# A change to a kernel

A Trainium2 kernel in raw Bass. Each change is traced through the code before it is run; then its result is given, and at the end why.

## The inputs

The reference program's inputs, by name, type and shape:

~~~text
x: float32 [32, 256, 256]
ctx_1024: float32 [32, 256, 256]
g_xattn: float32 [1]
g_ffn: float32 [1]
L0_xattn_Wq: float32 [256, 1024]
L0_xattn_Wkv: float32 [256, 2048]
L0_xattn_Wout: float32 [1024, 256]
L0_xattn_bout: float32 [256]
L0_ffn_ln1_g: float32 [256]
L0_ffn_ln1_b: float32 [256]
L0_ffn_w1: float32 [1024, 256]
L0_ffn_b1: float32 [1024]
L0_ffn_ln2_g: float32 [1024]
L0_ffn_ln2_b: float32 [1024]
L0_ffn_w2: float32 [256, 1024]
L0_ffn_b2: float32 [256]
~~~

## The kernel

This version passes the check below. Parts that the changes do not touch are left out, as marked.

~~~python
from contextlib import ExitStack
import concourse.bass as bass
from concourse import mybir
F32 = mybir.dt.float32
BF16 = mybir.dt.bfloat16
F16 = mybir.dt.float16
ALU = mybir.AluOpType
ACT = mybir.ActivationFunctionType
AX = mybir.AxisListType
P = 128
D = 256
H = 1024
KD = D // P
KH = H // P
T = 4
TOKENS = 32 * 256
S = TOKENS // (P * T)
LN_EPS = 1e-5
QEPS = 1e-5
QMAX = 127.0
ROUND = 1.5 * 2.0 ** 23
HALF = 1536.0
ROUND_H = ROUND + 0x6600
NPART = 3
NPROD = NPART * NPART
ROWS = 32
def wait(engine, sem, value):
    if isinstance(value, int) and value <= 0:
        return
    engine.wait_ge(sem, value)
class Step:
    def __init__(self, i, u):
        self.i, self.u = i, u
        self.own = u
        self.other = 1 - u
    def has(self, d):
        return not isinstance(self.i, int) or 0 <= 2 * self.i + self.u + d < S
    def count(self, per, d, extra=0, most=S):
        n = self.i * (2 * per) + (per * (self.u + d) + extra)
        return min(n, per * most) if isinstance(n, int) else n
    def pairs(self, d):
        return min(16 * (self.i + d // 2 + 1), 8 * S) if isinstance(self.i, int) \
            else self.i * 16 + 16 * (d // 2 + 1)
def block_kernel(nc, x, ctx_in, g_x, g_f, Wkv, Wout, bout, ln1_g, ln1_b, w1, b1, ln2_g, ln2_b, w2, b2,
# ... lines 45 to 48 left out
    parts_dram = nc.dram_tensor("split_vectors", (4, NPROD, H), BF16, kind="Internal").ap()
    stack = ExitStack()
    with stack:
        def sb(name, shape, dt=F32):
            return stack.enter_context(nc.sbuf_tensor(name, shape, dt))
        def sem(name):
            return stack.enter_context(nc.semaphore(name))
# ... lines 56 to 60 left out
        half_neg = sb("half_neg", [P, T])
# ... lines 62 to 73 left out
        g2_bc = sb("g2_bc", [P, H])
# ... lines 75 to 84 left out
        x1 = sb("x1", [P, 2, T, D])
        x1b = sb("x1b", [P, 2, T, D])
        res = sb("res", [P, 2, T, D])
        h1 = sb("h1", [P, T, D])
# ... lines 89 to 97 left out
        var1 = sb("var1", [P, T])
        rstd1 = sb("rstd1", [P, T])
        amax1 = sb("amax1", [P, T])
        amax1_inv = sb("amax1_inv", [P, T])
# ... lines 102 to 104 left out
        usq = sb("usq", [P, T])
        var2 = sb("var2", [P, T])
        rstd2 = sb("rstd2", [P, 2, T])
        stat = sb("stat", [P, T, 3])
        rest = sb("rest", [P, T, 3])
# ... lines 110 to 116 left out
        def lend(buffer, half, blocks):
            return buffer[:, 2 * half:2 * half + 2, :].rearrange("p t n -> p (t n)") \
                .rearrange("p (k n) -> p k n", k=blocks)
# ... lines 120 to 122 left out
        slot_a, slot_b, slot_c = [stack.enter_context(nc.psum_tensor(n, [P, 1024], F32))
                                  for n in ("slot_a", "slot_b", "slot_c")]
        bank_q = stack.enter_context(nc.psum_tensor("bank_q", [P, 512], F32))
        bank_f = stack.enter_context(nc.psum_tensor("bank_f", [P, 512], F32))
        def low_halves(rows_):
            return rows_.bitcast(F16).rearrange("p (n two) -> p n two", two=2)[:, :, 0]
        def second_bank(t):
            return (slot_a, slot_b)[t // 2][:, 512 * (t % 2):512 * (t % 2 + 1)].bitcast(F16)
# ... lines 131 to 147 left out
        attn_done, x1_done = sem("attn_done"), sem("x1_done")
        norm_steps, var1_done = sem("norm_steps"), sem("var1_done")
        rstd1_done = sem("rstd1_done")
        n1_done, h1_gain, h1_done = sem("n1_done"), sem("h1_gain"), sem("h1_done")
        q1_steps, q1_done = sem("q1_steps"), sem("q1_done")
        q1T_done, q1T_copied = sem("q1T_done"), sem("q1T_copied")
        hid_done, gelu_done = sem("hid_done"), sem("gelu_done")
        square_done, var2_done = sem("square_done"), sem("var2_done")
        rstd2_done, dev2_done = sem("rstd2_done"), sem("dev2_done")
        gain2_done, x1b_done = sem("gain2_done"), sem("x1b_done")
        corr_done, y_done, amax2_done = sem("corr_done"), sem("y_done"), sem("amax2_done")
        q2_steps, q2_done = sem("q2_steps"), sem("q2_done")
        q2T_done, q2T_copied = sem("q2T_done"), sem("q2T_copied")
        ffn_done, final_done = sem("ffn_done"), sem("final_done")
        split_steps = sem("split_steps")
        rows_done, rows_copied = sem("rows_done"), sem("rows_copied")
        def steps(engine, body):
            for step in range(-2, 4):
                body(Step(step // 2, step % 2), step)
            with engine.Fori(2, S // 2 - 1) as i:
                body(Step(i, 0))
                body(Step(i, 1))
            for step in range(S - 2, S + 2):
                body(Step(step // 2, step % 2), step)
        block = stack.enter_context(nc.Block())
        @block.sync
        def _(sp):
            def load(m, half, parity, released):
                wait(sp, ctxT_done, released * 2)
                sp.dma_start(c_in[:, parity, :], c_v[m].squeeze(0) if half else c_v[m]) \
                    .then_inc(c_loaded[parity], 16)
                wait(sp, x1_done, released * 2)
                sp.dma_start(x_in[:, parity, :], x_v[m].squeeze(0) if half else x_v[m]) \
                    .then_inc(x_loaded[parity], 16)
            def store(m, half, parity, finished):
                wait(sp, final_done, finished)
                sp.dma_start(o_v[m].squeeze(0) if half else o_v[m],
                             res[:, parity, :, :].rearrange("p t d -> p (t d)")) \
                    .then_inc(stored[parity], 16)
            sp.dma_start(wv_raw[:, :, :], Wkv[:, H:2 * H].rearrange("(k p) n -> p k n", p=P)) \
                .then_inc(wv_in, 16)
            load(0, False, 0, 0)
            sp.dma_start(w1_raw[:, :, :], w1.rearrange("(k p) n -> p k n", p=P)).then_inc(w1_in, 16)
            sp.dma_start(w2_raw[:, :, :], w2.rearrange("(k p) n -> p k n", p=P)).then_inc(w2_in, 16)
            load(1, False, 1, 0)
            for m in range(2, 5):
                load(m, False, m % 2, m - 1)
            with sp.Fori(0, S // 2 - 3) as j:
                for v in (0, 1):
                    load(bass.ds(j * 2 + (5 + v), 1), True, (5 + v) % 2, j * 2 + (4 + v))
                    store(bass.ds(j * 2 + v, 1), True, v, j * (2 * T) + T * (1 + v))
            load(S - 1, False, 1, S - 2)
            for m in range(S - 6, S):
                store(m, False, m % 2, T * (m + 1))
            for parity in (0, 1):
                sp.wait_ge(stored[parity], 16 * (S // 2))
        @block.gpsimd
        def _(pool):
            nc.gpsimd.memset(ident_f[:, :], 0.0).then_inc(consts, 1)
            nc.gpsimd.memset(vec[:, :], 0.0).then_inc(vec_zero, 1)
            nc.gpsimd.memset(ones_f[:, :], 1.0).then_inc(consts, 1)
            pool.wait_ge(consts, 2)
            nc.gpsimd.affine_select(out=ident_f[:, :], in_=ident_f[:, :], compare_op=ALU.not_equal,
                                    fill=1.0, base=0, pattern=[[-1, P]], channel_multiplier=1) \
                .then_inc(consts, 1)
            pool.wait_ge(consts, 3)
            nc.gpsimd.tensor_copy(ident_b[:, :], ident_f[:, :]).then_inc(consts, 1)
            nc.gpsimd.tensor_copy(ident_h[:, :], ident_f[:, :]).then_inc(consts, 1)
            nc.gpsimd.memset(ones_b[:, :], 1.0).then_inc(consts, 1)
            nc.gpsimd.memset(bout_rows[:, :], 0.0).then_inc(rows_zero, 1)
            nc.gpsimd.memset(half_neg[:, :], -0.5).then_inc(consts, 1)
            nc.gpsimd.memset(parts[:, :, :], 0.0).then_inc(consts, 1)
            nc.gpsimd.memset(stat[:, :, :], 0.0).then_inc(consts, 1)
            nc.gpsimd.memset(b1_rows[:, :, :].bitcast(F32), 0.0).then_inc(rows_zero, 1)
            nc.gpsimd.memset(ln2_rows[:, :, :].bitcast(F32), 0.0).then_inc(rows_zero, 1)
            pool.wait_ge(consts, 9)
            pool.wait_ge(bc_in, 64)
            def body(st, step=None):
                def gain(t):
                    wait(pool, q2T_done, st.count(T, -1))
                    wait(pool, gelu_done, st.count(T, 0, t + 1))
                    nc.gpsimd.tensor_tensor(y[:, st.own, t, :], u[:, t, :], g2_bc[:, :],
                                            ALU.mult).then_inc(gain2_done, 1)
                def gain_and_bias():
                    wait(pool, n1_done, st.count(1, 1, 1))
                    nc.gpsimd.tensor_tensor(
                        h1[:, :, :], h1[:, :, :], g1_bc[:, :].unsqueeze(1).to_broadcast([P, T, D]),
                        ALU.mult).then_inc(h1_gain, 1)
                    wait(pool, h1_gain, st.count(1, 1, 1))
                    nc.gpsimd.tensor_tensor(
                        h1[:, :, :], h1[:, :, :], bl1_bc[:, :].unsqueeze(1).to_broadcast([P, T, D]),
                        ALU.add).then_inc(h1_done, 1)
                def residual_and_bias(d, h):
                    parity = st.own if d == 0 else st.other
                    two = slice(2 * h, 2 * h + 2)
                    wait(pool, wfactors, 1)
                    wait(pool, x1_done, st.count(2, d, h + 1))
                    wait(pool, final_done, st.count(T, d - 2, 2 * h + 2))
                    nc.gpsimd.tensor_tensor(
                        x1b[:, parity, two, :], x1[:, parity, two, :],
                        b2_bc[:, :].unsqueeze(1).to_broadcast([P, 2, D]), ALU.add) \
                        .then_inc(x1b_done, 1)
                if st.has(1):
                    gain_and_bias()
                if st.has(0):
                    residual_and_bias(0, 1)
                    gain(0)
                    gain(1)
                    gain(2)
                    gain(3)
                    wait(pool, var2_done, st.count(1, 0, 1))
                    nc.gpsimd.tensor_tensor(rstd2[:, st.own, :], var2[:, :], half_neg[:, :],
                                            ALU.pow).then_inc(rstd2_done, 1)
                if st.has(2):
                    wait(pool, var1_done, st.count(1, 2, 1))
                    nc.gpsimd.tensor_tensor(rstd1[:, :], var1[:, :], half_neg[:, :], ALU.pow) \
                        .then_inc(rstd1_done, 1)
                if st.has(1):
                    residual_and_bias(1, 0)
            steps(pool, body)
        @block.scalar
        def _(act):
            act.dma_start(tg[:, 0:1], g_x.rearrange("(a n) -> a n", a=1).to_broadcast([P, 1])) \
                .then_inc(gates_in, 16)
            act.dma_start(tg[:, 1:2], g_f.rearrange("(a n) -> a n", a=1).to_broadcast([P, 1])) \
                .then_inc(gates_in, 16)
            act.wait_ge(vec_zero, 1)
            for n, v in enumerate((b1, ln2_g, ln2_b, bout)):
                act.dma_start(vec[n:n + 1, 0:v.shape[0]], v.rearrange("(a n) -> a n", a=1)) \
                    .then_inc(vec_in, 16)
            act.dma_start(wout_raw[:, :, :], Wout.rearrange("(k p) n -> p k n", p=P)) \
                .then_inc(wout_in, 16)
            for dst, v in ((g1_bc, ln1_g), (bl1_bc, ln1_b), (g2_bc, ln2_g), (b2_bc, b2)):
                act.dma_start(dst[:, :], v.rearrange("(a n) -> a n", a=1)
                              .to_broadcast([P, v.shape[0]])).then_inc(bc_in, 16)
# ... lines 283 to 303 left out
            def weight_copies(w, dst):
                for n, slot in enumerate((slot_a, slot_b)):
                    act.wait_ge(wT_done, 2 * w + n + 1)
                    nc.scalar.activation(dst[n], slot[:, :], ACT.Copy, bias=-ROUND) \
                        .then_inc(wT_copied, 1)
            def body(st, step=None):
                def gelu(t):
                    wait(act, hid_done, st.count(T, 0, t + 1))
                    wait(act, gain2_done, st.count(T, -1, t + 1))
                    if t == 0:
                        wait(act, var2_done, st.count(1, 0))
                    nc.scalar.activation(u[:, t, :], (slot_a, slot_b)[t % 2][:, :], ACT.Gelu,
                                         scale=d1[:, st.own, t:t + 1], accum_out=usum[:, t:t + 1]) \
                        .then_inc(gelu_done, 1)
                def square(t):
                    wait(act, gelu_done, st.count(T, 0, t + 1))
                    wait(act, square_done, st.count(T, 0, t - 1) if t else st.count(T, 0))
                    nc.scalar.activation(junk[:, t % 2, :], u[:, t, :], ACT.Square, scale=-float(H),
                                         bias=usum[:, t:t + 1], accum_out=usq[:, t:t + 1]) \
                        .then_inc(square_done, 1)
                def quantise(t):
                    wait(act, q2_steps, st.count(10, -1, 5 * (t // 2) + 5))
                    nc.scalar.activation(y[:, st.other, t, :], y[:, st.other, t, :], ACT.Copy,
                                         scale=s2[:, t:t + 1], bias=ROUND_H).then_inc(q2_done, 1)
                def take_turned(t):
                    wait(act, q2T_done, st.count(T, -1, t + 1))
                    wait(act, ffn_done, st.count(T, -1, t - 1))
                    nc.scalar.activation(q2T[:, t % 2, :], second_bank(t), ACT.Copy, bias=-HALF).then_inc(q2T_copied, 1)
                def take_context(h):
                    half = slice(512 * h, 512 * (h + 1))
                    wait(act, ctxT_done, st.count(2, 2, h + 1))
                    wait(act, attn_done, st.count(2, 1, h + 1))
                    nc.scalar.copy(ctxT[:, half], bank_q[:, :]).then_inc(ctxT_copied, 1)
                def take_first():
                    wait(act, q1T_done, st.count(1, 1, 1))
                    wait(act, hid_done, st.count(T, 1))
                    nc.scalar.activation(q1T[:, :], bank_q[:, :].bitcast(F16), ACT.Copy,
                                         bias=-HALF).then_inc(q1T_copied, 1)
                def take_statistics():
                    wait(act, rows_done, st.count(1, 1, 1, S + 1))
                    wait(act, corr_done, st.count(T, 0))
                    wait(act, hid_done, st.count(T, 1))
                    nc.scalar.copy(rows[:, :], slot_c[:, 0:P // 2].bitcast(BF16)) \
                        .then_inc(rows_copied, 1)
                if step == -1:
                    weight_copies(0, [w1T[:, k, :] for k in range(KD)])
                if step == 0:
                    weight_copies(1, [w2T[:, 4 * n:4 * n + 4, :].rearrange("p k d -> p (k d)")
                                      for n in range(2)])
                if st.has(0):
                    gelu(0)
                    gelu(1)
                if st.has(2):
                    take_context(0)
                if st.has(0):
                    square(0)
                    gelu(2)
                    square(1)
                    gelu(3)
                if st.has(2):
                    take_context(1)
                if st.has(0):
                    square(2)
                    square(3)
                if st.has(-1):
                    quantise(0)
                    quantise(1)
                    take_turned(0)
                    take_turned(1)
                    quantise(2)
                if st.has(1):
                    take_first()
                if st.has(1) or st.has(0):
                    take_statistics()
                if st.has(-1):
                    quantise(3)
                    take_turned(2)
                    take_turned(3)
            steps(act, body)
        @block.vector
        def _(dve):
            dve.wait_ge(vec_in, 64)
            nc.vector.tensor_copy(vec_parts[:, 0, :], vec[:, :]).then_inc(prep, 1)
            dve.wait_ge(prep, 1)
            nc.vector.tensor_tensor(vec_rest[:, :], vec[:, :], vec_parts[:, 0, :], ALU.subtract) \
                .then_inc(prep, 1)
            dve.wait_ge(prep, 2)
            nc.vector.tensor_copy(vec_parts[:, 1, :], vec_rest[:, :]).then_inc(prep, 1)
            dve.wait_ge(prep, 3)
            nc.vector.tensor_tensor(vec_rest[:, :], vec_rest[:, :], vec_parts[:, 1, :],
                                    ALU.subtract).then_inc(prep, 1)
# ... lines 395 to 400 left out
            def prepare_weights(w):
# ... lines 402 to 417 left out
                if w == 0:
                    nc.vector.tensor_scalar(deq1_inv[:, :], wscale[:, 0:1], QMAX, None, ALU.mult)
                    nc.vector.tensor_scalar(deq1[:, :], wmean[:, 0:1], 1.0 / QMAX, None, ALU.mult) \
                        .then_inc(prep, 1)
                else:
                    nc.vector.tensor_scalar(deq2[:, :], wmean[:, 1:2], tg[:, 1:2], 1.0 / QMAX,
                                            ALU.mult, ALU.mult).then_inc(wfactors, 1)
            def body(st, step=None):
                def split(n):
                    shape = [P, T, 3, NPART]
                    if n == 0:
                        wait(dve, dev2_done, st.count(1, 1))
                        wait(dve, q1_steps, st.count(4, 1, 4))
                        wait(dve, rows_done, st.count(1, 1, 0, S + 1))
                    else:
                        wait(dve, split_steps, st.count(5, 1, n, S + 1))
                    if n % 2 == 0:
                        value = (stat, rest, rest)[n // 2]
                        op = nc.vector.tensor_copy(
                            parts_q[:, :, :, 3 * (n // 2):3 * (n // 2) + 3],
                            value[:, :, :].unsqueeze(3).to_broadcast(shape))
                    else:
                        value = (stat, rest)[n // 2]
                        op = nc.vector.tensor_tensor(rest[:, :, :], value[:, :, :],
                                                     parts_q[:, :, :, 3 * (n // 2)], ALU.subtract)
                    op.then_inc(split_steps, 1)
                def normalise(t):
                    if t == 0:
                        wait(dve, rstd1_done, st.count(1, 2, 1))
                        wait(dve, q1_done, st.count(1, 1, 1))
                    op = nc.vector.tensor_scalar(h1[:, t, :], x1[:, st.own, t, :],
                                                 mean1[:, t:t + 1], rstd1[:, t:t + 1],
                                                 ALU.subtract, ALU.mult)
                    if t == T - 1:
                        op.then_inc(n1_done, 1)
                def ln2_row(t):
                    row = y[:, st.other, t, :]
                    wait(dve, corr_done, st.count(T, -1, t + 1))
                    wait(dve, gain2_done, st.count(T, -1, t + 1))
                    nc.vector.tensor_tensor(row, row, slot_c[:, :], ALU.add) \
                        .then_inc(y_done, 1)
                def ln2_max(t):
                    wait(dve, y_done, st.count(T, -1, t + 1))
                    nc.vector.tensor_reduce(amax2[:, t:t + 1], y[:, st.other, t, :], AX.X, ALU.max,
                                            apply_absolute_value=True).then_inc(amax2_done, 1)
                def final(d, pair):
                    parity = st.own if d == -2 else st.other
                    wait(dve, ffn_done, st.count(T, d, 2 * pair + 2))
                    wait(dve, x1b_done, st.count(2, d, pair + 1))
                    if pair == 0:
                        wait(dve, stored[parity],
                             st.pairs(-4) if d == -2 else st.pairs(-2 if st.u else -4))
                    for t in (2 * pair, 2 * pair + 1):
                        nc.vector.scalar_tensor_tensor(
                            out=res[:, parity, t, :], in0=bank_f[:, D * (t % 2):D * (t % 2 + 1)],
                            scalar=d2[:, t:t + 1], in1=x1b[:, parity, t, :], op0=ALU.mult,
                            op1=ALU.add).then_inc(final_done, 1)
                def residual(h):
                    wait(dve, attn_done, st.count(2, 2, h + 1))
                    if h == 0:
                        wait(dve, x_loaded[st.own], st.pairs(2))
                    wait(dve, x1b_done, st.count(2, 0, h + 1))
                    nc.vector.scalar_tensor_tensor(
                        out=x1[:, st.own, 2 * h:2 * h + 2, :].rearrange("p t d -> p (t d)"),
                        in0=bank_q[:, :], scalar=tg[:, 0:1],
                        in1=x_in[:, st.own, 512 * h:512 * (h + 1)], op0=ALU.mult, op1=ALU.add) \
                        .then_inc(x1_done, 1)
                def statistics(t):
                    if t % 2 == 0:
                        wait(dve, x1_done, st.count(2, 2, t // 2 + 1))
                    op = nc.vector.bn_stats(bn[:, t, :], x1[:, st.own, t, :])
                    if t == T - 1:
                        op.then_inc(norm_steps, 1)
                def join_statistics(n):
                    wait(dve, norm_steps, st.count(4, 2, n + 1))
                    if n == 0:
                        nc.vector.tensor_tensor(mean1[:, :], bn[:, :, 1], bn[:, :, 4], ALU.add)
                        nc.vector.tensor_tensor(gap1[:, :], bn[:, :, 1], bn[:, :, 4], ALU.subtract)
                        nc.vector.tensor_tensor(var1[:, :], bn[:, :, 2], bn[:, :, 5], ALU.add) \
                            .then_inc(norm_steps, 1)
                    elif n == 1:
                        nc.vector.tensor_scalar(mean1[:, :], mean1[:, :], 0.5, None, ALU.mult)
                        nc.vector.tensor_tensor(gap1[:, :], gap1[:, :], gap1[:, :], ALU.mult) \
                            .then_inc(norm_steps, 1)
                    elif n == 2:
                        nc.vector.scalar_tensor_tensor(
                            out=var1[:, :], in0=gap1[:, :], scalar=D / 4.0, in1=var1[:, :],
                            op0=ALU.mult, op1=ALU.add).then_inc(norm_steps, 1)
                    else:
                        nc.vector.tensor_scalar(var1[:, :], var1[:, :], (1.0 + LN_EPS) / D,
                                                LN_EPS * LN_EPS, ALU.mult, ALU.add) \
                            .then_inc(var1_done, 1)
                def second_scales(pair, n):
                    two = slice(2 * pair, 2 * pair + 2)
                    if n == 0:
                        wait(dve, amax2_done, st.count(T, -1, 2 * pair + 2))
                        wait(dve, rstd2_done, st.count(1, -1, 1))
                        nc.vector.tensor_tensor(amax2_g[:, two], amax2[:, two],
                                                rstd2[:, st.other, two], ALU.mult) \
                            .then_inc(q2_steps, 1)
                    elif n == 1:
                        wait(dve, q2_steps, st.count(10, -1, 5 * pair + 1))
                        nc.vector.tensor_scalar(amax2_g[:, two], amax2_g[:, two], QEPS, None,
                                                ALU.max).then_inc(q2_steps, 1)
                    elif n == 2:
                        wait(dve, q2_steps, st.count(10, -1, 5 * pair + 2))
                        nc.vector.reciprocal(amax2_inv[:, two], amax2_g[:, two]) \
                            .then_inc(q2_steps, 1)
                        nc.vector.tensor_scalar(d2[:, two], amax2_g[:, two], deq2[:, 0:1], None,
                                                ALU.mult).then_inc(q2_steps, 1)
                    else:
                        wait(dve, q2_steps, st.count(10, -1, 5 * pair + 4))
                        nc.vector.scalar_tensor_tensor(
                            out=s2[:, two], in0=amax2_inv[:, two], scalar=QMAX,
                            in1=rstd2[:, st.other, two], op0=ALU.mult, op1=ALU.mult) \
                            .then_inc(q2_steps, 1)
                def first_scales(n):
                    if n == 0:
                        wait(dve, h1_done, st.count(1, 1, 1))
                        nc.vector.tensor_reduce(amax1[:, :], h1[:, :, :], AX.X, ALU.max,
                                                apply_absolute_value=True).then_inc(q1_steps, 1)
                    elif n == 1:
                        wait(dve, q1_steps, st.count(4, 1, 1))
                        nc.vector.tensor_scalar(amax1[:, :], amax1[:, :], QEPS, None, ALU.max) \
                            .then_inc(q1_steps, 1)
                    elif n == 2:
                        wait(dve, q1_steps, st.count(4, 1, 2))
                        nc.vector.reciprocal(amax1_inv[:, :], amax1[:, :]).then_inc(q1_steps, 1)
                    else:
                        wait(dve, q1_steps, st.count(4, 1, 3))
                        wait(dve, gelu_done, st.count(T, 0))
                        nc.vector.tensor_scalar(s1[:, :], amax1_inv[:, :], QMAX, None, ALU.mult)
                        nc.vector.tensor_scalar(stat[:, :, 2], amax1_inv[:, :], deq1_inv[:, 0:1],
                                                None, ALU.mult)
                        nc.vector.tensor_scalar(d1[:, st.other, :], amax1[:, :], deq1[:, 0:1], None,
                                                ALU.mult).then_inc(q1_steps, 1)
                def quantise(t):
                    if t == 0:
                        wait(dve, q1_steps, st.count(4, 1, 4))
                        wait(dve, q1T_done, st.count(1, 1))
                    op = nc.vector.tensor_scalar(q1[:, t, :], h1[:, t, :], s1[:, t:t + 1],
                                                 ROUND_H, ALU.mult, ALU.add)
                    if t == T - 1:
                        op.then_inc(q1_done, 1)
                def variance():
                    wait(dve, square_done, st.count(T, 0, T))
                    wait(dve, split_steps, st.count(5, 0, 5, S + 1))
                    nc.vector.tensor_scalar(stat[:, :, 0], usum[:, :], -1.0 / H, None, ALU.mult)
                    nc.vector.tensor_scalar(var2[:, :], usq[:, :], 1.0 / float(H) ** 3, LN_EPS,
                                            ALU.mult, ALU.add).then_inc(var2_done, 1)
                def deviation():
                    wait(dve, rstd2_done, st.count(1, 0, 1))
                    nc.vector.tensor_tensor(stat[:, :, 1], var2[:, :], rstd2[:, st.own, :],
                                            ALU.mult).then_inc(dev2_done, 1)
                if step == -1:
                    prepare_weights(0)
                    dve.wait_ge(prep, 8)
                if step == 0:
                    prepare_weights(1)
                    dve.wait_ge(wfactors, 2)
                if step == -2:
                    dve.wait_ge(tanh_done, 1)
                if st.has(-1):
                    ln2_row(0)
                    ln2_max(0)
                    ln2_row(1)
                    ln2_max(1)
                if st.has(-2):
                    final(-2, 1)
                if st.has(2):
                    residual(0)
                for n in range(4):
                    if st.has(-1):
                        second_scales(0, n)
                    if st.has(2) and n < 2:
                        statistics(n)
                    if st.has(1) and n == 2:
                        first_scales(0)
                if st.has(-1):
                    ln2_row(2)
                if st.has(1):
                    first_scales(1)
                if st.has(-1):
                    ln2_max(2)
                if st.has(1):
                    first_scales(2)
                if st.has(-1):
                    ln2_row(3)
                if st.has(1):
                    first_scales(3)
                if st.has(2):
                    residual(1)
                if st.has(0):
                    variance()
                if st.has(-1):
                    ln2_max(3)
                for n in range(4):
                    if st.has(-1):
                        second_scales(1, n)
                    if st.has(2) and n < 2:
                        statistics(n + 2)
                if st.has(0):
                    deviation()
                for n in range(5):
                    if st.has(1) or st.has(0):
                        split(n)
                    if st.has(2) and n < 4:
                        join_statistics(n)
                    if st.has(1) and n < 4:
                        quantise(n)
                if st.has(-1):
                    final(-1, 0)
                if st.has(2):
                    for t in range(T):
                        normalise(t)
            steps(dve, body)
        @block.tensor
        def _(pe):
            pe.wait_ge(consts, 9)
            pe.wait_ge(wv_in, 16)
            for n, slot in enumerate((slot_a, slot_b)):
                for m in range(4):
                    for k in range(KD):
                        turned = nc.tensor.transpose(
                            slot[:, m * D + k * P:m * D + (k + 1) * P],
                            wv_raw[:, k, (4 * n + m) * P:(4 * n + m + 1) * P], ident_f[:, :])
                turned.then_inc(wv_turned, 1)
            pe.wait_ge(wout_in, 16)
            pe.wait_ge(wv_copied, 2)
            for k in range(KD):
# ... lines 648 to 665 left out
            def body(st, step=None):
                def turn_context(h):
                    if h == 0:
                        wait(pe, c_loaded[st.own], st.pairs(2))
                        wait(pe, q1T_copied, st.count(1, 1))
                        wait(pe, x1_done, st.count(2, 2))
                    else:
                        wait(pe, x1_done, st.count(2, 2, 1))
                    for b in range(T * KD // 2):
                        c = h * T * KD // 2 + b
                        turned = nc.tensor.transpose(bank_q[:, b * P:(b + 1) * P],
                                                     c_in[:, st.own, c * P:(c + 1) * P],
                                                     ident_f[:, :])
                    turned.then_inc(ctxT_done, 1)
                def attention(h):
                    wait(pe, ctxT_copied, st.count(2, 2, h + 1))
                    for t in (2 * h, 2 * h + 1):
                        acc = bank_q[:, (t % 2) * D:(t % 2 + 1) * D]
                        nc.tensor.matmul(acc, ones_b[:, :], bout_rows[:, :], start=True, stop=False)
                        for k in range(KD):
                            b = t * KD + k
                            product = nc.tensor.matmul(acc, ctxT[:, b * P:(b + 1) * P],
                                                       wvo[:, k, :], start=False,
                                                       stop=(k == KD - 1))
                    product.then_inc(attn_done, 1)
                def turn_statistics():
                    wait(pe, y_done, st.count(T, 0))
                    wait(pe, split_steps, st.count(5, 1, 5, S + 1))
                    nc.tensor.transpose(slot_c[:, 0:P // 2].bitcast(BF16),
                                        parts[:, :, :].rearrange("p t r -> p (t r)"),
                                        ident_b[:, :]).then_inc(rows_done, 1)
                def correction(d, t):
                    wait(pe, rows_copied, st.count(1, d + 1, 1, S + 1))
                    wait(pe, y_done, st.count(T, d, t))
                    for n in range(2):
                        terms = nc.tensor.matmul(slot_c[:, 512 * n:512 * (n + 1)], rows[:, :],
                                                 ln2_rows[:, t, 512 * n:512 * (n + 1)],
                                                 start=True, stop=True)
                    terms.then_inc(corr_done, 1)
                def hidden(t):
                    slot = (slot_a, slot_b)[t % 2]
                    if t == 0:
                        wait(pe, q1T_copied, st.count(1, 0, 1))
                        wait(pe, rows_copied, st.count(1, 0, 1, S + 1))
                        wait(pe, gelu_done, st.count(T, 0, -1))
                        wait(pe, q2T_copied, st.count(T, -1, -2))
                    elif t == 1:
                        wait(pe, gelu_done, st.count(T, 0))
                        wait(pe, q2T_copied, st.count(T, -1))
                    else:
                        wait(pe, gelu_done, st.count(T, 0, t - 1))
                    for n in range(2):
                        half = slice(512 * n, 512 * (n + 1))
                        nc.tensor.matmul(slot[:, half], rows[:, :], b1_rows[:, t, half],
                                         start=True, stop=False)
                        for k in range(KD):
                            product = nc.tensor.matmul(
                                slot[:, half], q1T[:, (t * KD + k) * P:(t * KD + k + 1) * P],
                                w1T[:, k, half], start=False, stop=(k == KD - 1))
                    product.then_inc(hid_done, 1)
                def turn_second(t):
                    wait(pe, gelu_done, st.count(T, 0, 3 + t // 2))
                    wait(pe, q2_done, st.count(T, -1, t + 1))
                    for k in range(KH):
                        turned = nc.tensor.transpose(
                            second_bank(t)[:, k * P:(k + 1) * P],
                            low_halves(y[:, st.other, t, k * P:(k + 1) * P]), ident_h[:, :])
                    turned.then_inc(q2T_done, 1)
                def second_product(d, t):
                    wait(pe, q2T_copied, st.count(T, d, t + 1))
                    if t % 2 == 0:
                        wait(pe, final_done, st.count(T, d, t))
                    for k in range(KH):
                        product = nc.tensor.matmul(bank_f[:, (t % 2) * D:(t % 2 + 1) * D],
                                                   q2T[:, t % 2, k * P:(k + 1) * P], w2T[:, k, :],
                                                   start=(k == 0), stop=(k == KH - 1))
                    product.then_inc(ffn_done, 1)
                def turn_first():
                    wait(pe, q1_done, st.count(1, 1, 1))
                    wait(pe, x1_done, st.count(2, 3))
                    for c in range(T * KD):
                        turned = nc.tensor.transpose(
                            bank_q[:, :].bitcast(F16)[:, c * P:(c + 1) * P],
                            low_halves(q1[:, c // KD, (c % KD) * P:(c % KD + 1) * P]),
                            ident_h[:, :])
                    turned.then_inc(q1T_done, 1)
                if step == -2:
                    pe.wait_ge(wvo_copied, 1)
                    pe.wait_ge(bout_in, 16)
                if step == -1:
                    turn_weights(0, lambda n, j: w1_raw[:, j, n * P:(n + 1) * P])
                if step == 0:
                    turn_weights(1, lambda n, j: w2_raw[:, j % KD, (4 * n + j // KD) * P:
                                                        (4 * n + j // KD + 1) * P])
                    pe.wait_ge(wT_copied, 4)
                    pe.wait_ge(rows_in, 16 * 2 * T)
                if st.has(0):
                    hidden(0)
                if st.has(-1):
                    correction(-1, 1)
                if st.has(-2):
                    second_product(-2, 2)
                if st.has(0):
                    hidden(1)
                if st.has(-2):
                    second_product(-2, 3)
                if st.has(2):
                    turn_context(0)
                if st.has(0):
                    hidden(2)
                if st.has(2):
                    attention(0)
                if st.has(0):
                    hidden(3)
                if st.has(-1):
                    correction(-1, 2)
                if st.has(2):
                    turn_context(1)
                if st.has(-1):
                    correction(-1, 3)
                if st.has(2):
                    attention(1)
                if st.has(-1):
                    turn_second(0)
                    turn_second(1)
                    second_product(-1, 0)
                    second_product(-1, 1)
                if st.has(1):
                    turn_first()
                if st.has(1) or st.has(0):
                    turn_statistics()
                if st.has(-1):
                    turn_second(2)
                if st.has(0):
                    correction(0, 0)
                if st.has(-1):
                    turn_second(3)
            steps(pe, body)
_INS = ['x', 'ctx_1024', 'g_xattn', 'g_ffn', 'L0_xattn_Wkv', 'L0_xattn_Wout', 'L0_xattn_bout',
        'L0_ffn_ln1_g', 'L0_ffn_ln1_b', 'L0_ffn_w1', 'L0_ffn_b1', 'L0_ffn_ln2_g', 'L0_ffn_ln2_b',
        'L0_ffn_w2', 'L0_ffn_b2']
def kernel(**inputs):
# ... lines 808 to 813 left out
    for name in _INS:
        a = _np.ascontiguousarray(inputs[name])
        arrays[f"in_{name}"] = a
        args.append(nc.dram_tensor(f"in_{name}", a.shape, _mybir.dt.from_np(a.dtype),
                                   kind="ExternalInput").ap())
    shape = inputs['x'].shape
    args.append(nc.dram_tensor("out_0", shape, _mybir.dt.float32, kind="ExternalOutput").ap())
# ... lines 821 to 824 left out
~~~

## The check

Each version is built for the chip and then run in the instruction-level simulator with its race detector on. The run must end, and the outputs must be finite and agree with the reference within bounds. A version can fail by a data race, a semaphore race, a deadlock, NaN or inf, wrong values, a read of memory that it has not written, or a refusal by the build. The simulator fills memory that was never written with NaN and refuses most reads of bytes that still belong to an earlier tile.

## Change 1, to the kernel above

~~~diff
--- before.py
+++ after.py
@@ -223,10 +223,11 @@
             pool.wait_ge(consts, 9)
             pool.wait_ge(bc_in, 64)
             def body(st, step=None):
-                def gain(t):
-                    wait(pool, q2T_done, st.count(T, -1))
-                    wait(pool, gelu_done, st.count(T, 0, t + 1))
-                    nc.gpsimd.tensor_tensor(y[:, st.own, t, :], u[:, t, :], g2_bc[:, :],
+                def gain(d, t):
+                    parity = st.own if d == 0 else st.other
+                    wait(pool, q2T_done, st.count(T, d - 1))
+                    wait(pool, gelu_done, st.count(T, d, t + 1))
+                    nc.gpsimd.tensor_tensor(y[:, parity, t, :], u[:, t, :], g2_bc[:, :],
                                             ALU.mult).then_inc(gain2_done, 1)
                 def gain_and_bias():
                     wait(pool, n1_done, st.count(1, 1, 1))
@@ -247,23 +248,28 @@
                         x1b[:, parity, two, :], x1[:, parity, two, :],
                         b2_bc[:, :].unsqueeze(1).to_broadcast([P, 2, D]), ALU.add) \
                         .then_inc(x1b_done, 1)
-                if st.has(1):
-                    gain_and_bias()
-                if st.has(0):
-                    residual_and_bias(0, 1)
-                    gain(0)
-                    gain(1)
-                    gain(2)
-                    gain(3)
+                def root_first():
+                    wait(pool, var1_done, st.count(1, 1, 1))
+                    nc.gpsimd.tensor_tensor(rstd1[:, :], var1[:, :], half_neg[:, :], ALU.pow) \
+                        .then_inc(rstd1_done, 1)
+                def root_second():
                     wait(pool, var2_done, st.count(1, 0, 1))
                     nc.gpsimd.tensor_tensor(rstd2[:, st.own, :], var2[:, :], half_neg[:, :],
                                             ALU.pow).then_inc(rstd2_done, 1)
-                if st.has(2):
-                    wait(pool, var1_done, st.count(1, 2, 1))
-                    nc.gpsimd.tensor_tensor(rstd1[:, :], var1[:, :], half_neg[:, :], ALU.pow) \
-                        .then_inc(rstd1_done, 1)
-                if st.has(1):
-                    residual_and_bias(1, 0)
+                if st.has(1):
+                    root_first()
+                if st.has(-1):
+                    gain(-1, 3)
+                if st.has(0):
+                    residual_and_bias(0, 0)
+                if st.has(1):
+                    gain_and_bias()
+                if st.has(0):
+                    residual_and_bias(0, 1)
+                    root_second()
+                    gain(0, 0)
+                    gain(0, 1)
+                    gain(0, 2)
             steps(pool, body)
         @block.scalar
         def _(act):
@@ -353,30 +359,34 @@
                 if st.has(0):
                     gelu(0)
                     gelu(1)
-                if st.has(2):
-                    take_context(0)
-                if st.has(0):
+                if st.has(0):
+                    gelu(0)
+                    gelu(1)
                     square(0)
                     gelu(2)
+                if st.has(2):
+                    take_context(0)
+                if st.has(0):
                     square(1)
                     gelu(3)
-                if st.has(2):
-                    take_context(1)
-                if st.has(0):
                     square(2)
-                    square(3)
                 if st.has(-1):
                     quantise(0)
                     quantise(1)
+                if st.has(0):
+                    square(3)
+                if st.has(2):
+                    take_context(1)
+                if st.has(-1):
                     take_turned(0)
                     take_turned(1)
                     quantise(2)
-                if st.has(1):
-                    take_first()
+                    quantise(3)
                 if st.has(1) or st.has(0):
                     take_statistics()
-                if st.has(-1):
-                    quantise(3)
+                if st.has(1):
+                    take_first()
+                if st.has(-1):
                     take_turned(2)
                     take_turned(3)
             steps(act, body)
@@ -443,9 +453,9 @@
                     op.then_inc(split_steps, 1)
                 def normalise(t):
                     if t == 0:
-                        wait(dve, rstd1_done, st.count(1, 2, 1))
-                        wait(dve, q1_done, st.count(1, 1, 1))
-                    op = nc.vector.tensor_scalar(h1[:, t, :], x1[:, st.own, t, :],
+                        wait(dve, rstd1_done, st.count(1, 1, 1))
+                        wait(dve, q1_done, st.count(1, 1))
+                    op = nc.vector.tensor_scalar(h1[:, t, :], x1[:, st.other, t, :],
                                                  mean1[:, t:t + 1], rstd1[:, t:t + 1],
                                                  ALU.subtract, ALU.mult)
                     if t == T - 1:
@@ -488,8 +498,8 @@
                     op = nc.vector.bn_stats(bn[:, t, :], x1[:, st.own, t, :])
                     if t == T - 1:
                         op.then_inc(norm_steps, 1)
-                def join_statistics(n):
-                    wait(dve, norm_steps, st.count(4, 2, n + 1))
+                def join_statistics(d, n):
+                    wait(dve, norm_steps, st.count(4, d, n + 1))
                     if n == 0:
                         nc.vector.tensor_tensor(mean1[:, :], bn[:, :, 1], bn[:, :, 4], ALU.add)
                         nc.vector.tensor_tensor(gap1[:, :], bn[:, :, 1], bn[:, :, 4], ALU.subtract)
@@ -579,57 +589,89 @@
                     dve.wait_ge(tanh_done, 1)
                 if st.has(-1):
                     ln2_row(0)
+                if st.has(1):
+                    join_statistics(1, 3)
+                if st.has(-1):
                     ln2_max(0)
                     ln2_row(1)
+                if st.has(1):
+                    normalise(0)
+                if st.has(-1):
                     ln2_max(1)
+                if st.has(1):
+                    normalise(1)
+                if st.has(-1):
+                    second_scales(0, 0)
+                if st.has(1):
+                    normalise(2)
+                    normalise(3)
+                if st.has(-1):
+                    ln2_row(2)
+                    second_scales(0, 1)
+                    second_scales(0, 2)
+                    second_scales(0, 3)
+                    ln2_max(2)
+                    ln2_row(3)
+                if st.has(2):
+                    residual(0)
+                if st.has(-1):
+                    ln2_max(3)
+                if st.has(2):
+                    statistics(0)
                 if st.has(-2):
                     final(-2, 1)
-                if st.has(2):
-                    residual(0)
-                for n in range(4):
-                    if st.has(-1):
-                        second_scales(0, n)
-                    if st.has(2) and n < 2:
-                        statistics(n)
-                    if st.has(1) and n == 2:
-                        first_scales(0)
-                if st.has(-1):
-                    ln2_row(2)
+                if st.has(1):
+                    first_scales(0)
+                if st.has(-1):
+                    second_scales(1, 0)
+                if st.has(0):
+                    variance()
                 if st.has(1):
                     first_scales(1)
                 if st.has(-1):
-                    ln2_max(2)
+                    second_scales(1, 1)
                 if st.has(1):
                     first_scales(2)
                 if st.has(-1):
-                    ln2_row(3)
+                    second_scales(1, 2)
                 if st.has(1):
                     first_scales(3)
                 if st.has(2):
+                    statistics(1)
+                if st.has(-1):
+                    second_scales(1, 3)
+                if st.has(1):
+                    quantise(0)
+                if st.has(0):
+                    deviation()
+                if st.has(1):
+                    quantise(1)
+                if st.has(1) or st.has(0):
+                    split(0)
+                if st.has(1):
+                    quantise(2)
+                if st.has(1) or st.has(0):
+                    split(1)
+                if st.has(1):
+                    quantise(3)
+                if st.has(1) or st.has(0):
+                    split(2)
+                if st.has(2):
                     residual(1)
-                if st.has(0):
-                    variance()
-                if st.has(-1):
-                    ln2_max(3)
-                for n in range(4):
-                    if st.has(-1):
-                        second_scales(1, n)
-                    if st.has(2) and n < 2:
-                        statistics(n + 2)
-                if st.has(0):
-                    deviation()
-                for n in range(5):
-                    if st.has(1) or st.has(0):
-                        split(n)
-                    if st.has(2) and n < 4:
-                        join_statistics(n)
-                    if st.has(1) and n < 4:
-                        quantise(n)
+                if st.has(1) or st.has(0):
+                    split(3)
+                if st.has(2):
+                    statistics(2)
+                if st.has(1) or st.has(0):
+                    split(4)
+                if st.has(2):
+                    statistics(3)
+                    join_statistics(2, 0)
                 if st.has(-1):
                     final(-1, 0)
                 if st.has(2):
-                    for t in range(T):
-                        normalise(t)
+                    join_statistics(2, 1)
+                    join_statistics(2, 2)
             steps(dve, body)
         @block.tensor
         def _(pe):
@@ -763,31 +805,30 @@
                     hidden(0)
                 if st.has(-1):
                     correction(-1, 1)
+                if st.has(0):
+                    hidden(1)
+                    hidden(2)
+                if st.has(-1):
+                    correction(-1, 2)
+                if st.has(2):
+                    turn_context(0)
+                if st.has(0):
+                    hidden(3)
+                if st.has(-1):
+                    correction(-1, 3)
+                if st.has(2):
+                    attention(0)
                 if st.has(-2):
                     second_product(-2, 2)
-                if st.has(0):
-                    hidden(1)
-                if st.has(-2):
                     second_product(-2, 3)
                 if st.has(2):
-                    turn_context(0)
-                if st.has(0):
-                    hidden(2)
-                if st.has(2):
-                    attention(0)
-                if st.has(0):
-                    hidden(3)
-                if st.has(-1):
-                    correction(-1, 2)
-                if st.has(2):
                     turn_context(1)
-                if st.has(-1):
-                    correction(-1, 3)
-                if st.has(2):
-                    attention(1)
                 if st.has(-1):
                     turn_second(0)
                     turn_second(1)
+                if st.has(2):
+                    attention(1)
+                if st.has(-1):
                     second_product(-1, 0)
                     second_product(-1, 1)
                 if st.has(1):
~~~

### Trace

1. The hunks in the diff's order.
 - Pool `gain(d, t)`: now takes `d`; touches `y` parity, `q2T_done`, `gelu_done`, `gain2_done`.
 - Pool body: `root_first` at distance 1 opens the step; `gain(-1, 3)` moves to the next step; both `residual_and_bias` calls are at distance 0; `root_second` precedes `gain(0, 0..2)`.
 - Scalar body: `take_context`, `quantise`, `square(3)`, `take_statistics` and `take_first` are reordered, and two `gelu` lines are added; touches `slot_a`, `slot_b`, `u`, `usum`, `gelu_done`, `bank_q`.
 - Vector `normalise`: distance 2 becomes 1, `st.own` becomes `st.other`, and the `q1_done` count drops by one.
 - Vector `join_statistics(d, n)`: its distance becomes an argument.
 - Vector body: reordered, with `join_statistics(1, 3)` and `normalise` moved to the following step.
 - Tensor body: `hidden(1)` and `hidden(2)` directly follow `correction(-1, 1)`; `second_product(-2, 2/3)` go later; `turn_second` precedes `attention(1)`.

2. Counts. With s = 2i+u, `count(per, d, extra)` is per·(s+d)+extra, and a result at or below 0 is skipped by `wait`. The first steps are s = -2, -1 and 0.

3. Step -2, where only `has(2)` holds. PE runs `turn_context(0)`, `attention(0)`, `turn_context(1)`, `attention(1)`. ACT runs `take_context(0)` and `take_context(1)`. DVE runs `residual(0)`, `statistics(0)`, `statistics(1)`, `residual(1)`, `statistics(2)`, `statistics(3)`, then joins 0 to 2. Does anything wait in a circle? `turn_context(1)` needs `x1_done` >= 1, which `residual(0)` gives after `attention(0)`. `residual` needs `x1b_done` >= 2·(-2)+h+1, negative and skipped. The joins need `norm_steps` 1, 2 and 3, given by `statistics(3)`, join 0 and join 1. The step ends with `norm_steps` = 4 and `x1_done` = 2.

4. Step -1, where `has(2)` and `has(1)` hold. DVE `join_statistics(1, 3)` needs `norm_steps` >= 4·0+4 = 4, already there, and raises `var1_done` to 1. Pool `root_first` needs `var1_done` >= 1 and gives `rstd1_done` = 1. `normalise(0)` needs `rstd1_done` >= 1 and `q1_done` >= 0. Is the right half of `x1` read? The block written at s = -2 went to `st.own`, u = 0; at s = -1, u = 1 and `st.other` = 0, the same half. Pool `gain_and_bias` needs `n1_done` >= 1 and gives `h1_done` for `first_scales(0)`.

5. The join at the end of step -1 rewrites `mean1` and `var1`. Could it overtake the readers of the earlier block? `var1` was read by `root_first`, whose `rstd1_done` the vector engine has already waited on through `normalise(0)`. `mean1` is read by `normalise` on the same vector queue, and `h1_done`, which descends from `n1_done` on the last `normalise`, was waited on by `first_scales(0)`. Both are ordered.

6. Does moving `take_statistics` before `take_first` stall step -1? `turn_first` needs `q1_done` >= 1 and `x1_done` >= 2·2 = 4. DVE `residual(1)` supplies the latter after `quantise(3)` and `split(2)`, whose waits (`q1_steps` 4, `rows_done` 0, `split_steps` 1 and 2) are met. `turn_statistics` then needs `split_steps` >= 5, which `split(4)` reaches without `take_statistics` or `take_first`. ACT gets `rows_done` 1, then `q1T_done` 1. No cycle appears up to here. `prepare_weights` and `turn_weights` are only partly printed or left out, and the diff does not touch them.

7. Step 0, scalar engine. The context lines of the hunk are kept:
 `if st.has(0):` / `gelu(0)` / `gelu(1)`
 and the added lines directly below are
 `if st.has(0):` / `gelu(0)` / `gelu(1)` / `square(0)` / `gelu(2)`.
 Is this only the way the diff is drawn, with the first pair removed elsewhere? The removed lines there are only the guard and `take_context(0)`, then a guard. The header says 34 new lines, and counting context plus added lines of the hunk gives 34 with both pairs present. So ACT issues gelu(0), gelu(1), gelu(0), gelu(1), square(0), gelu(2), and so on: six increments of `gelu_done` per step where every waiter counts T = 4.

8. What orders the second `gelu(0)` at s = 0? Its waits are `hid_done` >= 1, `gain2_done` >= 4·(-1)+1 = -3 (skipped) and `var2_done` >= 0 (skipped). It reads all 1024 columns of `slot_a`, two PSUM banks.

9. Who else touches `slot_a` then? The tensor engine runs `hidden(0)`, `hidden(1)`, `hidden(2)`. `hidden(2)` writes `(slot_a, slot_b)[0]`, thus `slot_a`, after `wait(pe, gelu_done, st.count(T, 0, t - 1))`, that is `gelu_done` >= 1. The first `gelu(0)` alone meets it. The second `gelu(0)` comes two places later on ACT, and `hidden(2)` waits for nothing that follows it. In the other direction the second `gelu(0)` needs only `hid_done` >= 1, not the 3 that would follow `hidden(2)`.

10. Does another path order them? `rows_copied` and `q1T_copied` were waited on in `hidden(0)`, before this point. `turn_context(0)` and later PE work come after `hidden(2)`. No semaphore joins the two accesses. A PE write and a ScalarE read of the same banks on all quadrants are unordered; the Trainium skill's page on PSUM says that two engines on one bank and quadrant at once raise PSUM_COLLISION and that the reader mostly gets wrong data.

11. The second `gelu(1)` reads `slot_b` in the same way, while `hidden(3)` writes `slot_b` after only `gelu_done` >= 2. That is a second unordered pair.

12. Is Pool's read of `u` a third pair at s = 0? `gain(0, 0)` follows `root_second`, which needs `var2_done` >= 1, after all four squares. The second gelu writes to `u` come before those squares, so at this step the pair is ordered.

13. Could the extra increments hang step 0 before this? Larger values only open waits of the form `wait_ge` earlier, and PE reaches `hidden(2)` with `hid_done` = 2 and `gelu_done` >= 1. Every increment comes from one in-order engine, so no semaphore has two competing sources here. From s = 1 the counter runs ahead by 2 per step, and `hidden(0)` there could overwrite `slot_a` before `gelu(2)` has read it. That comes after the first fault.

14. Remaining places, briefly. `gain(-1, 3)` uses `st.other`, the half written by the previous step's other gains, and its `q2T_done` count of T·(s-2) matches the shifted distance. `residual_and_bias(0, 0)` keeps the `x1b_done` order h = 0 then 1 per block.

15. Weighing: steps -2 and -1 trace through. At s = 0 the duplicated `gelu(0)` reads `slot_a` unordered with `hidden(2)`, on every schedule. Wrong values would follow from the same overlap, but the race detector should meet the unordered access first. The forecast is a data race on PSUM.

Verdict before the run: it fails with a data race (chance of passing: 2 in 100).

### Result

The version failed with a data race.

~~~text
PsumBankConflict: PSUM bank conflict (core 0): Activation READ(slot_a) and the earlier PE WRITE(slot_a) both use PSUM bank 0, partitions 0-31, and nothing orders them: the earlier instruction is PE instruction #130 and engine Activation is only synchronized with PE instructions through #127.
Prior Instruction I-2288 :  PE Matmult out=[dt.float32@slot_a_set:[[1024, 128], [1, 512]]] in=[dt.bfloat16@w1T_set+1024:[[2048, 128], [1, 512]], dt.bfloat16@q1T_set+640:[[1024, 128], [1, 128]]] start_tensor_calc=False stop_tensor_calc=True tile_size=(128, 128) tile_position=(0, 0) 
Current Instruction I-490 : ACT Activation wait:S[hid_done]>=1 out=[dt.float32@u_set:[[4096, 128], [1, 1024]], dt.float32@usum_set:[[4, 128], [1, 1]]] in=[dt.float32@slot_a_set:[[1024, 128], [1, 1024]], 0, dt.float32@d1_set:[[8, 128], [1, 1]], 0] func=ActivationFunctionType.Gelu  update:S[gelu_done]++1
~~~

## Trying a fix

Steps 7 to 9 found this fault: I-490 is the second `gelu(0)`, waiting only for `hid_done` >= 1, and PE instruction #130 belongs to `hidden(2)`, beyond the synchronized #127. The repair must leave one `gelu(0)`, `gelu(1)` pair per step; removing the duplicate also cures `slot_b`.

~~~diff
--- before.py
+++ after.py
@@ -360,7 +360,4 @@
                     gelu(0)
                     gelu(1)
-                if st.has(0):
-                    gelu(0)
-                    gelu(1)
                     square(0)
                     gelu(2)
~~~

One pair leaves four `gelu_done` increments per step, so `hidden(2)` and `hidden(3)` wait for the only earlier reader of their slot. The remaining risk is a second fault in the new order. The printed waits of `gain(-1, 3)`, both roots, `normalise`, the joins and the swapped takes trace without a circle, also in the last steps. `mean1`, `var1`, `s2` and `d2` stay ordered. The left-out preparation lines are the main uncertainty, so a pass is likely. Chance of passing: 90 in 100.

The patched version passed the check.

The pass confirms the cause, and the patched version, which was not run on a chip, is cured by taking out the duplicate pair. It adds no order and gives up none of the change's reordering; the `slot_b` pair goes with the same lines, though no run tested it alone. "the only earlier reader of their slot" is false: `gelu(2)` and `take_turned` of earlier work read `slot_a` too, and the waits of `hidden(0)` hold them.

## Why change 1 failed

The Trainium skill's PSUM page gives the rule: a TensorE write and a ScalarE read that collide on a bank and quadrant raise an error on the chip, and the reader mostly gets wrong data. Before the change, `gelu_done` >= `st.count(T, 0, t - 1)` protected these lines: with one `gelu(t)` for each `t` of a block, this count proved that the last read of the slot's earlier contents had finished.

The trace in hindsight. Steps 7 to 10 decided it.

Step 7 lists `square(0)` and `gelu(2)` among "the added lines directly below"; both are unchanged context, and the added lines are the guard, `gelu(0)` and `gelu(1)`. Its count of 34 lines and six increments holds.

Step 13 is false in "`hidden(0)` there could overwrite `slot_a` before `gelu(2)` has read it": at s = 1 `hidden(0)` also waits for `rows_copied` >= 2, given by `take_statistics` after all gelus of s = 0 on the in-order scalar queue.

The patched version keeps every reordering of the change. Its pass in the simulator speaks for that order as a whole, and not for each hunk alone.

To carry over. When a reordering diff adds calls, write out each engine's resulting list of calls and check that none occurs more often than its counts allow. A duplicate can read a buffer whose next writer was already released by the first copy's increment.
